# A change to a kernel

A Trainium2 kernel in raw Bass. Each change is traced through the code before it is run; then its result is given, and at the end why.

## The inputs

From the reference program:

~~~python
kernel_name = 'mk_gnn_preln_d2_gnn_r64_96c50f'
~~~

The reference program's inputs, by name, type and shape:

~~~text
x: float32 [50000, 128]
src: int32 [12500]
dst: int32 [12500]
edge_attr_128: float32 [12500, 128]
edge_weight1: float32 [12500, 1]
L0_gnn_W_in: float32 [128, 128]
L0_gnn_b_in: float32 [128]
L0_gnn_Wq: float32 [2, 128, 128]
L0_gnn_bq: float32 [2, 128]
L0_gnn_Wk: float32 [2, 128, 128]
L0_gnn_bk: float32 [2, 128]
L0_gnn_Wv: float32 [2, 128, 128]
L0_gnn_bv: float32 [2, 128]
L0_gnn_We: float32 [2, 1, 128]
L0_gnn_Wskip: float32 [2, 128, 128]
L0_gnn_bskip: float32 [2, 128]
L0_gnn_Wbeta: float32 [2, 384, 1]
L0_gnn_bn_gamma: float32 [2, 128]
L0_gnn_bn_beta: float32 [2, 128]
L1_gnn_u: float32 [64, 128]
L1_gnn_W1a: float32 [256, 256]
L1_gnn_b1a: float32 [256]
L1_gnn_W1b: float32 [256, 128]
L1_gnn_b1b: float32 [128]
L1_gnn_W2a: float32 [384, 256]
L1_gnn_b2a: float32 [256]
L1_gnn_W2b: float32 [256, 128]
L1_gnn_b2b: float32 [128]
~~~

## The kernel

This version passes the check below. Parts that the changes do not touch are left out, as marked.

~~~python
from collections import namedtuple
from contextlib import ExitStack, contextmanager
import concourse.bass as bass
from concourse import mybir
ALU = mybir.AluOpType
ACT = mybir.ActivationFunctionType
F32 = mybir.dt.float32
I32 = mybir.dt.int32
NODES, EDGES, D, HEADS, LAYERS = 50000, 12500, 128, 4, 2
HD = D // HEADS
TILE, TILES = 125, 4
CH = TILE * TILES
NCHUNK, ECHUNK = NODES // CH, EDGES // CH
# ... lines 14 to 22 left out
def made(k):
    return k + AHEAD + 1
def pipeline(eng, n, unroll, stages, peel=0):
    head = max(lag for lag, _ in stages) + peel
    turns = (n - head) // unroll
    def peeled(t):
        for lag, stage in stages:
            if 0 <= t - lag < n:
                stage(t - lag, (t - lag) % unroll, (t - lag) // unroll)
    for t in range(head):
        peeled(t)
    with eng.Fori(0, turns) as i:
        for s in range(unroll):
            for lag, stage in stages:
                d = head + s - lag
                stage(unroll * i + d, d % unroll, i + d // unroll)
    for t in range(head + unroll * turns, n + head - peel):
        peeled(t)
# ... lines 41 to 46 left out
def phase(nc, name, also=()):
# ... lines 48 to 56 left out
    with ExitStack() as ctx:
        yield Group(
            sb=lambda n, s, d=F32: ctx.enter_context(nc.sbuf_tensor(f"{name}_{n}", s, d)),
            ps=lambda n, s=(128, 512): ctx.enter_context(nc.psum_tensor(f"{name}_{n}", list(s), F32)),
            stage=lambda n: sem(n, AHEAD),
            count=lambda n: sem(n),
            loaded=lambda n, u: [sem(f"{n}{s}") for s in range(u)],
            stored=lambda n, u: [sem(f"{n}{s}", 16) for s in range(u)],
# ... lines 65 to 68 left out
def hold(sp, seen, sem, value):
    sp.wait_ge(sem, value)
    sp.sem_inc(seen, 1)
def rows_of(table, row0):
    return table[bass.ds(row0, CH), :].rearrange("(p j) f -> p (j f)", j=TILES)
def cols_of(table, col0, n=CH):
    return table[:, bass.ds(col0, n)]
# ... lines 76 to 84 left out
def flat(buf, q):
    return buf[:, q].rearrange("p j f -> p (j f)")
def tile_cols(t, j, ordered):
    return t[:, j:CH:TILES] if ordered else t[:, j * TILE:(j + 1) * TILE]
def by_tile(ps):
    return ps[:, 0:CH].rearrange("f (j p) -> f j p", j=TILES)
def in_order(t, ordered):
    return t.rearrange("f (p j) -> f j p", j=TILES) if ordered else t.rearrange("f (j p) -> f j p", j=TILES)
def prepare(nc, a, w, scratch, early):
    with phase(nc, "prep") as ph, nc.Block() as block:
        loaded, ones_made, pool_made = ph.count("loaded"), ph.count("ones_made"), ph.count("pool_made")
# ... lines 96 to 112 left out
        def _(sp):
            def load(dst, src):
# ... lines 115 to 136 left out
        def _(act):
            def load(dst, src):
# ... lines 139 to 208 left out
        def _(pe):
            pe.wait_ge(loaded, all_loaded)
            pe.wait_ge(ones_made, 8)
            for l in range(LAYERS):
                last = pe.transpose(ps[:, l * D:(l + 1) * D], w.Wskip[:, l], w.ident[:])
# ... lines 214 to 218 left out
            for h in range(2):
                last = pe.matmul(psg[:, 300 + h:301 + h], w2u[:, h * 128:(h + 1) * 128], ucol[:], start=True, stop=True)
            last.then_inc(pe_made, 1)
def norm_stats(dve, x, st, stats_made):
    for j in range(x.shape[1]):
        last = dve.bn_stats(st[:, j], x[:, j])
    last.then_inc(stats_made, 1)
def norm_aggr(dve, st, mv, stats_seen, aggr_made):
    dve.sem_inc(stats_seen, 1)
    for j in range(st.shape[1]):
        last = dve.bn_aggr(mv[:, j], st[:, j])
# ... lines 230 to 232 left out
def norm_relu(act, xn, x, rstd, nb, sem):
    for j in range(x.shape[1]):
        last = act.activation(xn[:, j], x[:, j], ACT.Relu, bias=nb[:, j:j + 1], scale=rstd[:, j:j + 1])
    last.then_inc(sem, 1)
def to_T(pe, ps, rows, ident, sem):
    for j in range(TILES):
        last = pe.transpose(ps[:, j * TILE:(j + 1) * TILE], rows[:, j], ident[0:TILE, 0:TILE])
    last.then_inc(sem, 1)
def to_rows(pe, ps, t, ident, ordered, sem):
    for j in range(TILES):
        last = pe.transpose(ps[0:TILE, j * D:(j + 1) * D], tile_cols(t, j, ordered), ident[:])
    last.then_inc(sem, 1)
def first_layer_in(nc, a, w, scratch, early, edge):
    U, X, DST, SRC, BY_ACT = 6, 18, 4, 5, (0, 2)
    chunks = NCHUNK + 2 * ECHUNK
    rounds = chunks // U
    with phase(nc, "first", (early.written, early.flagged)) as ph:
        index = ph.sb("index", [TILE, 2, 2, TILES], I32)
        x = ph.sb("x", [TILE, X, TILES, D])
        xn = ph.sb("xn", [TILE, 2, TILES, D])
        st = ph.sb("st", [TILE, 2, TILES, 6])
        mv = ph.sb("mv", [TILE, 2, U * TILES, 2])
        rstd, nb = (ph.sb(n, [TILE, 2, U * TILES]) for n in ("rstd", "nb"))
        ve, half_bits, guess_bits = ph.sb("ve", [TILE, U * TILES]), ph.sb("half_bits", [TILE, U * TILES], I32), ph.sb("guess_bits", [TILE, U * TILES], I32)
        root, part = ph.sb("root", [TILE, 2, U * TILES]), ph.sb("part", [TILE, 2, U * TILES])
        h0, sig = ph.sb("h0", [128, 2, CH]), ph.sb("sig", [128, 2, CH])
        h1, y = ph.sb("h1", [128, DST, CH]), ph.sb("y", [128, SRC, CH])
        cont, ywn = ph.sb("cont", [128, 2, CH]), ph.sb("ywn", [128, CH])
        psT, psW, psX, psZ = ([ph.ps(f"{n}{s}") for s in range(2)] for n in ("psT", "psW", "psX", "psZ"))
        x_loaded = ph.loaded("x_loaded", X)
# ... lines 263 to 286 left out
        with nc.Block() as block:
            @block.sync
            def _(sp):
                ph.start(sp)
                def load(k):
# ... lines 292 to 332 left out
            def _(pool):
                def fetch(k):
# ... lines 335 to 337 left out
                    end, half = (q - 2) // 2, q % 2
# ... lines 339 to 349 left out
            def _(dve):
# ... lines 351 to 356 left out
                def stats(k):
# ... lines 358 to 360 left out
                def aggr(k):
# ... lines 362 to 371 left out
                def newton(i):
                    def step(k):
                        if k % U != U - 1:
                            return
                        s = k // U % 2
                        guess = root[:, i - 1] if i else guess_bits[:].bitcast(F32)
                        after(dve.tensor_tensor(part[:, 0], ve[:], guess, ALU.mult))
                        after(dve.scalar_tensor_tensor(out=part[:, 1], in0=part[:, 0], scalar=-0.5, in1=guess, op0=ALU.mult, op1=ALU.mult))
                        if i == 2:
                            dve.wait_ge(m.xn, made(k - 2 * U))
                        after(dve.scalar_tensor_tensor(out=rstd[:, s] if i == 2 else root[:, i], in0=part[:, 1], scalar=1.5, in1=guess,
                                                       op0=ALU.add, op1=ALU.mult))
                        if i == 2:
                            dve.scalar_tensor_tensor(out=nb[:, s], in0=mv[:, s, :, 0], scalar=-1.0, in1=rstd[:, s],
                                                     op0=ALU.mult, op1=ALU.mult).then_inc(m.nb, 1)
# ... lines 387 to 407 left out
                def ystats(k):
# ... lines 409 to 424 left out
            def _(pe):
                def turn(k):
# ... lines 427 to 443 left out
            def _(act):
                def make_xn(k):
# ... lines 446 to 508 left out
def dense_second(nc, a, w, scratch, edge):
    U = 8
    with phase(nc, "second") as ph:
# ... lines 512 to 516 left out
        sig = ph.sb("sig", [128, 2, CH])
# ... lines 518 to 535 left out
        def edges(stage, unit=4):
            def step(k, q, r):
                if k % unit == 0:
                    c = k // unit
                    stage(c, c % 2, c // 2)
            return step
        with nc.Block() as block:
            @block.sync
            def _(sp):
                ph.start(sp)
                sp.dma_start(src[:], a["src"].rearrange("(p t) -> p t", t=NCHUNK)).then_inc(src_loaded, 16)
                def load(t, q, r):
# ... lines 548 to 614 left out
            def _(dve):
# ... lines 616 to 633 left out
                def ystats(k, q, r):
                    dve.wait_ge(m.y, made(k))
                    dve.bn_stats(w.ystats[:, k * 6:k * 6 + 6], y[:, k % 6]).then_inc(m.ystats, 1)
                def spread(c, s, r):
# ... lines 638 to 662 left out
            def _(pe):
                def turn(k, q, r):
# ... lines 665 to 680 left out
def dense_last(nc, a, w, scratch, out):
    U = 8
    with phase(nc, "last") as ph:
# ... lines 684 to 689 left out
        xn = ph.sb("xn", [TILE, 2, TILES, D])
# ... lines 691 to 693 left out
        rstd = ph.sb("rstd", [TILE, 4, TILES])
        nb = ph.sb("nb", [TILE, 4, TILES])
        g = ph.sb("g", [128, 2, CH])
        hid = ph.sb("hid", [128, 4, 2, CH])
        o = ph.sb("o", [TILE, U, TILES, D])
        psR = [ph.ps(f"psR{s}") for s in range(2)]
        psT, psE = ph.ps("psT"), ph.ps("psE")
        psH = [ph.ps(f"psH{h}") for h in range(2)]
        psO = [ph.ps(f"psO{s}") for s in range(2)]
        y_loaded, x_loaded = ph.loaded("y_loaded", 4), ph.loaded("x_loaded", 4)
# ... lines 704 to 712 left out
        def edges(stage, unit=4):
            def step(k, q, r):
                if q % unit == 0:
                    stage(2 * r + q // unit, q // unit, r)
            return step
        with nc.Block() as block:
            @block.sync
            def _(sp):
                ph.start(sp)
                def load(t, q, r):
# ... lines 723 to 752 left out
            def _(act):
# ... lines 754 to 757 left out
                def make_xn(k, q, r):
                    act.wait_ge(m.nb, made(k))
                    act.wait_ge(m.xT, made(k - 2))
                    norm_relu(act, xn[:, q % 2], x1[:, q], rstd[:, q % 4], nb[:, q % 4], m.xn)
                def make_g(k, q, r):
                    act.wait_ge(m.xT, made(k))
                    act.wait_ge(m.hidden, made(k - 2))
                    act.activation(g[:, q % 2], psT[:, 0:CH], ACT.Identity).then_inc(m.g, 1)
                def make_hid0(k, q, r):
                    act.wait_ge(m.hidden, made(k))
                    act.wait_ge(m.o_ps, made(k - 4))
                    act.activation(hid[:, q % 4, 0], psH[0][:, 0:CH], ACT.Relu, bias=w.b2u[:, 0:1]).then_inc(m.hid0, 1)
                def edges_bn(c, s, r):
                    act.wait_ge(e_loaded[s], 48 * r + 48)
                    act.wait_ge(e.h3, made(c - 2))
                    act.activation(eact[:, s], eyn[:, s], ACT.Relu, bias=w.bn[:, 1:2], scale=w.bn_neg[:]).then_inc(e.bn, 1)
                pipeline(act, NCHUNK, U, [(9, make_hid0), (7, make_g), (5, make_xn), (0, bn), (3, edges(edges_bn))])
            @block.gpsimd
            def _(pool):
                def add_h2(k, q, r):
                    pool.wait_ge(x_loaded[q // 2], 64 * r + 64)
                    pool.wait_ge(m.x1, made(k - 4))
                    pool.tensor_tensor(xh[:, q % 4], xin[:, q], hin[:, q], ALU.add).then_inc(m.xh, 1)
                def make_rstd(k, q, r):
                    pool.wait_ge(m.aggr, made(k))
                    pool.wait_ge(m.xn, made(k - 4))
                    pool.tensor_tensor(ve[:, q % 4], mv[:, q % 4, :, 1], w.eps[0:TILE, 0:TILES], ALU.add).then_inc(m.eps, 1)
                    pool.wait_ge(m.eps, made(k))
                    pool.tensor_tensor(rstd[:, q % 4], ve[:, q % 4], w.power[0:TILE, 0:TILES], ALU.pow).then_inc(m.rstd, 1)
                def add_bias(k, q, r):
# ... lines 788 to 792 left out
            def _(dve):
                def make_x1(k, q, r):
# ... lines 795 to 799 left out
                    dve.tensor_tensor(flat(x1, q), psR[q % 2][0:TILE], flat(xh, q % 4), ALU.add).then_inc(m.x1, 1)
                def stats(k, q, r):
                    dve.wait_ge(m.x1, made(k))
                    dve.wait_ge(m.aggr, made(k - 4))
                    norm_stats(dve, x1[:, q], st[:, q % 4], m.stats)
                def aggr(k, q, r):
                    dve.wait_ge(m.stats, made(k))
                    dve.wait_ge(m.xn, made(k - 4))
                    norm_aggr(dve, st[:, q % 4], mv[:, q % 4], m.seen, m.aggr)
                def bias(k, q, r):
                    dve.wait_ge(m.rstd, made(k))
                    dve.wait_ge(m.xn, made(k - 4))
                    norm_bias(dve, nb[:, q % 4], mv[:, q % 4], rstd[:, q % 4], m.nb)
                def make_hid1(k, q, r):
                    dve.wait_ge(m.hidden, made(k))
                    dve.wait_ge(m.o_ps, made(k - 4))
                    dve.tensor_scalar(hid[:, q % 4, 1], psH[1][:, 0:CH], w.b2u[:, 1:2], 0.0, ALU.add, ALU.max).then_inc(m.hid1, 1)
                def make_o(k, q, r):
# ... lines 818 to 821 left out
                    dve.tensor_tensor(flat(o, q), psO[q % 2][0:TILE], flat(x1b, q), ALU.add).then_inc(m.o, 1)
# ... lines 823 to 826 left out
                def edges_rows(c, s, r):
                    dve.wait_ge(e.turned, made(c))
                    dve.wait_ge(e_stored[s], 32 * r + 16)
                    dve.tensor_tensor(flat(erows, s), psE[0:TILE], flat(exd, s), ALU.add).then_inc(e.rows, 1)
                pipeline(dve, NCHUNK, U, [(4, edges(edges_h3)), (6, edges(edges_rows)), (9, make_hid1), (4, bias), (2, make_x1), (11, make_o), (2, stats), (2, aggr)])
            @block.tensor
            def _(pe):
                def turn(k, q, r):
                    pe.wait_ge(m.bn, made(k))
                    pe.wait_ge(m.x1, made(k - 2))
                    to_rows(pe, psR[q % 2], act1[:, q % 2], w.ident, False, m.turned)
                def turn_back(k, q, r):
                    pe.wait_ge(m.xn, made(k))
                    pe.wait_ge(m.g, made(k - 1))
                    to_T(pe, psT, xn[:, q % 2], w.ident, m.xT)
                def hidden(k, q, r):
                    pe.wait_ge(m.g, made(k))
                    pe.wait_ge(m.hid0, made(k - 1))
                    pe.wait_ge(m.hid1, made(k - 1))
                    for h in range(2):
                        last = pe.matmul(psH[h][:, 0:CH], w.W2a[:, 0, h * 128:(h + 1) * 128], g[:, q % 2], start=True, stop=True)
                    last.then_inc(m.hidden, 1)
                def output(k, q, r):
                    pe.wait_ge(m.hid0, made(k))
                    pe.wait_ge(m.hid1, made(k))
                    pe.wait_ge(m.o, made(k - 2))
                    for j in range(TILES):
                        for h in range(2):
                            last = pe.matmul(psO[q % 2][0:TILE, j * D:(j + 1) * D], tile_cols(hid[:, q % 4, h], j, False), w.W2b[:, h],
                                             start=(h == 0), stop=(h == 1))
                    last.then_inc(m.o_ps, 1)
                def turn_edges(c, s, r):
                    pe.wait_ge(e.h3, made(c))
                    pe.wait_ge(e.rows, made(c - 1))
                    to_rows(pe, psE, eh3[:, s], w.ident, True, e.turned)
# ... lines 862 to 867 stand in the diff
    pool.sem_inc(seen, 1)
    for j in range(TILES):
        pool.indirect_dma_start(rows[:, j], None, table, bass.IndirectOffsetOnAxis(index[:, j:j + 1], 0),
                                bounds_check=table.shape[0] - 1, oob_is_err=False).then_inc(sem, 16)
def scatter_ends(pool, seen, table, rows, index, sem):
    pool.sem_inc(seen, 1)
    for j in range(TILES):
        pool.indirect_dma_start(table, bass.IndirectOffsetOnAxis(index[:, j:j + 1], 0), rows[:, j], None,
                                bounds_check=table.shape[0] - 1, oob_is_err=False).then_inc(sem, 16)
def steps(n, stages):
    for t in range(min(0, min(lag for lag, _ in stages)), n + max(lag for lag, _ in stages)):
        for lag, stage in stages:
            if 0 <= t - lag < n:
                stage(t - lag)
def weight_row(a, k):
    return a["edge_weight1"][k * CH:(k + 1) * CH, :].rearrange("e o -> o e")
def compact_flags(scratch):
    t = scratch.ct[0:1, 0:CH + 1]
    return bass.AP(t.tensor, t.offset, [[CH, ECHUNK], [1, CH + 1]])
# ... lines 887 to 890 left out
def attention(nc, a, w, scratch, l, edge):
    U, C = 4, ECHUNK
    with phase(nc, f"att{l}") as ph:
        hd, hs = edge.hd, edge.hs
        ew = ph.sb("ew", [1, U, CH])
        qs, prod = ph.sb("qs", [128, 2, CH]), ph.sb("prod", [128, 2, CH])
        sel = ph.sb("sel", [128, C, 128])
# ... lines 898 to 901 left out
        fwd, bwd, run, ex, wt = (ph.sb(n, [128, CH]) for n in ("fwd", "bwd", "run", "ex", "wt"))
# ... lines 903 to 905 left out
        vs, pv = qs, prod
        ewb = run_cont[:, :, 0:CH]
        o, sig, dx = (ph.sb(n, [128, 2, CH]) for n in ("o", "sig", "dx"))
        yd = edge.hs
        kj = dx
        bank = [ph.ps(f"bank{i}") for i in range(8)]
        psQ, psK, psS, psT = bank[0:2], bank[2:4], bank[4], bank[5]
        psV, psB = bank[0:2], bank[2:4]
        psX, psZ = [bank[4], bank[6]], [bank[5], bank[7]]
        ew_loaded, ewb_loaded, cont_loaded = (ph.loaded(n, U) for n in ("ew_loaded", "ewb_loaded", "cont_loaded"))
        win_loaded, made_first = ph.count("win_loaded"), ph.count("made_first")
        idx = ph.sb("idx", [TILE, C, TILES], I32)
        idx_loaded, moved = ph.loaded("idx_loaded", U), ph.loaded("moved", U)
        if l == 0:
# ... lines 920 to 927 stand in the diff
        LAST = C - 1
        with nc.Block() as block:
            @block.sync
            def _(sp):
                ph.start(sp)
                sp.wait_ge(made_first, 1)
                for h in range(HEADS):
                    sp.dma_start(cont[32 * h:32 * h + C], compact_flags(scratch)).then_inc(win_loaded, 16)
                def load_index(k):
                    q = k % U
                    if k >= U:
                        hold(sp, ph.seen, idx_loaded[q], 16 * (k // U))
                    sp.dma_start(idx[:, k], index_slot(scratch.src_row if l else scratch.end_index, k * CH)).then_inc(idx_loaded[q], 16)
                def store_hd(k):
                    sp.dma_start(cols_of(scratch.hdT, k * CH), hd[:, k]).then_inc(hd_stored, 16)
                def load_weights_wide(k):
                    q = k % U
                    hold(sp, ph.seen, m.kj, made(k - U))
                    sp.dma_start(ewb[:, q], weight_row(a, k).to_broadcast([128, CH])).then_inc(ewb_loaded[q], 16)
                def load_weight(k):
                    q = k % U
                    hold(sp, ph.seen, m.v, made(k - U))
                    sp.dma_start(ew[:, q], weight_row(a, k)).then_inc(ew_loaded[q], 16)
                def load_cont(k):
                    q = k % U
                    hold(sp, ph.seen, m.yn, made(k - U))
                    if k < U:
                        hold(sp, ph.seen, m.kj, made(LAST))
                    sp.dma_start(run_cont[:, q], cont_window(scratch, k * CH)).then_inc(cont_loaded[q], 16)
                def store_yd(k):
                    hold(sp, ph.seen, m.yn, made(k))
                    sp.dma_start(cols_of(scratch.ydT, k * CH), yd[:, k]).then_inc(yd_stored, 16)
                steps(C, [(0, load_index), (0, load_weights_wide)] + [(0, store_hd)] * l)
                if l == 1:
                    sp.wait_ge(counted, 1)
                    sp.dma_start(scratch.rcnt.rearrange("o (c e) -> (o c) e", e=CH), bwd[0:C]).then_inc(rcnt_stored, 16)
                steps(C, [(0, load_weight), (0, load_cont)] + [(4, store_yd)] * l)
# ... lines 965 to 970 stand in the diff
            def _(pe):
                def turn(k):
                    pe.wait_ge(moved[k % U], 16 * TILES * (k // U + 1))
                    pe.wait_ge(m.hs, made(k - 1))
                    to_T(pe, psT, rows[:, k % U], w.ident, m.xT)
                def query_key(k):
                    s = k % 2
                    if l == 1:
                        pe.wait_ge(m.hs, made(k))
                    pe.wait_ge(m.qs, made(k - 2))
# ... lines 981 to 986 stand in the diff
                def value(k):
                    if k < 2:
                        pe.wait_ge(m.kj, made(LAST))
                        pe.wait_ge(m.qs, made(LAST))
                    pe.wait_ge(ew_loaded[k % U], 16 * (k // U + 1))
                    pe.wait_ge(m.vs, made(k - 2))
                    pe.matmul(psV[k % 2][:, 0:CH], w.Wv[:, l], hs[:, k], start=True, stop=False)
                    pe.matmul(psV[k % 2][:, 0:CH], w.We[:, l], ew[:, k % U], start=False, stop=True).then_inc(m.v, 1)
                def spread(k):
                    pe.wait_ge(m.weight, made(0))
                    pe.wait_ge(m.pv, made(k - 2))
                    pe.matmul(psB[k % 2][:, 0:CH], sel[:, k], wt[:], start=True, stop=True).then_inc(m.spread, 1)
                def skip(k):
                    pe.wait_ge(m.dx, made(k - 2))
                    pe.wait_ge(m.sig, made(k - 2))
                    pe.matmul(psX[k % 2][:, 0:CH], w.Wskip[:, l], hd[:, k], start=True, stop=True)
                    pe.matmul(psZ[k % 2][:, 0:CH], w.gate_h[:, l], hd[:, k], start=True, stop=False).then_inc(m.xz, 1)
# ... lines 1004 to 1010 stand in the diff
                pool.memset(cont[:], 0.0).then_inc(made_first, 1)
                if l == 0:
                    pool.iota(er[:], [[CH, C], [1, TILES], [0, MAPW]], base=NODES, channel_multiplier=TILES).then_inc(made_first, 1)
                    pool.wait_ge(made_first, 2)
                def fetch(k):
                    q = k % U
                    pool.wait_ge(idx_loaded[q], 16 * (k // U) + 16)
                    pool.wait_ge(m.xT, made(k - U))
                    gather(pool, ph.seen, rows[:, q], scratch.h2, idx[:, k], moved[q])
                def scatter(k):
                    q = k % U
                    pool.wait_ge(idx_loaded[q], 16 * (k // U) + 16)
                    scatter_ends(pool, ph.seen, scratch.node_map, er[:, k], idx[:, k], moved[q])
                steps(C, [(0, fetch if l else scatter)])
            @block.scalar
            def _(act):
                def source(k):
                    act.wait_ge(m.xT, made(k))
                    act.activation(by_edge(hs[:, k]), by_tile(psT), ACT.Identity).then_inc(m.hs, 1)
                def query(k):
# ... lines 1031 to 1036 stand in the diff
                    act.activation(vs[:, k % 2], psV[k % 2][:, 0:CH], ACT.Identity, bias=w.bv[:, l:l + 1]).then_inc(m.vs, 1)
                def gate(k):
# ... lines 1039 to 1045 stand in the diff
            @block.vector
            def _(dve):
                n = 0
                def after(ins):
                    nonlocal n
                    n += 1
                    ins.then_inc(compact, 1)
                    dve.wait_ge(compact, n)
                def product(k):
                    s = k % 2
                    dve.wait_ge(ewb_loaded[k % U], 16 * (k // U + 1))
                    dve.wait_ge(m.qk, made(k))
                    dve.scalar_tensor_tensor(out=kj[:, s], in0=ewb[:, k % U], scalar=w.We_col[:, l:l + 1], in1=psK[s][:, 0:CH],
                                             op0=ALU.mult, op1=ALU.add).then_inc(m.kj, 1)
                    dve.wait_ge(m.kj, made(k))
                    dve.wait_ge(m.qs, made(k))
                    dve.wait_ge(m.score, made(k - 2))
                    dve.scalar_tensor_tensor(out=prod[:, s], in0=kj[:, s], scalar=w.bk[:, l:l + 1], in1=qs[:, s],
                                             op0=ALU.add, op1=ALU.mult).then_inc(m.prod, 1)
# ... lines 1065 to 1074 left out
                def prepare(k):
# ... lines 1076 to 1095 left out
                    elif k == 8:
                        dve.tensor_scalar(near_mask[:], near[:], -1.0, BIG, ALU.add, ALU.mult)
                        dve.tensor_scalar(through_mask[:], through[:], -1.0, BIG, ALU.add, ALU.mult)
                        for z, none in ((zmax, -BIG), (zsum, 0.0)):
                            dve.memset(z[:, 0, 31:32], none)
                            last = dve.memset(z[:, 1, 0:1], none)
                        after(last)
                    elif k == 9:
                        after(dve.tensor_tensor(ind[:], w.ident[:, 0:32], w.ident[:, 32:64], ALU.add))
# ... lines 1105 to 1121 left out
                steps(C, [(0, product), (0, prepare)] + [(0, count)] * l)
                score = psS[:, 0:CH]
                dve.wait_ge(m.score, made(LAST))
                if l == 1:
                    dve.wait_ge(rcnt_stored, 16)
                after(dve.tensor_tensor_scan(fwd[:], apart[:, 0:CH], score, -BIG, ALU.add, ALU.max))
# ... lines 1128 to 1132 left out
                dve.tensor_tensor(run[:], score, run[:], ALU.subtract).then_inc(shifted, 1)
# ... lines 1134 to 1142 left out
                dve.tensor_tensor(wt[:], ex[:], bwd[:], ALU.mult).then_inc(m.weight, 1)
                def weigh(k):
                    s = k % 2
                    dve.wait_ge(m.spread, made(k))
                    dve.wait_ge(m.vs, made(k))
                    dve.tensor_tensor(pv[:, s], psB[s][:, 0:CH], vs[:, s], ALU.mult).then_inc(m.pv, 1)
                def total(k):
                    s, q = k % 2, k % U
                    dve.wait_ge(cont_loaded[q], 16 * (k // U + 1))
                    dve.wait_ge(m.gated, made(k - 2))
                    dve.wait_ge(m.pv, made(k))
                    dve.wait_ge(m.o, made(k - 1))
                    dve.tensor_tensor_scan(o[:, s], run_cont[:, q, 0:CH], pv[:, s], o[:, 1 - s, CH - 1:CH] if k else 0.0,
                                           ALU.mult, ALU.add).then_inc(m.o, 1)
                def combine(k):
                    s, q = k % 2, k % U
                    dve.wait_ge(m.xz, made(k))
                    dve.wait_ge(m.o, made(k))
                    dve.scalar_tensor_tensor(out=dx[:, s], in0=psX[s][:, 0:CH], scalar=w.bskip[:, l:l + 1], in1=o[:, s],
                                             op0=ALU.add, op1=ALU.subtract).then_inc(m.dx, 1)
                    dve.wait_ge(m.sig, made(k))
                    dve.wait_ge(m.dx, made(k))
                    dve.tensor_tensor(dx[:, s], sig[:, s], dx[:, s], ALU.mult).then_inc(m.gx, 1)
                    dve.wait_ge(m.gx, made(k))
                    dve.tensor_tensor(dx[:, s], dx[:, s], o[:, s], ALU.add).then_inc(m.y, 1)
                    dve.wait_ge(m.y, made(k))
                    dve.scalar_tensor_tensor(out=yd[:, k], in0=run_cont[:, q, 1:CH + 1], scalar=-1.0, in1=dx[:, s], op0=ALU.add, op1=ALU.mult).then_inc(m.yn, 1)
                    dve.wait_ge(m.yn, made(k))
                    dve.bn_stats(w.ends[:, k * 6:k * 6 + 6], yd[:, k]).then_inc(m.ystats, 1)
                steps(C, [(0, weigh), (0, total), (1, combine)])
def edge_last(nc, a, w, scratch, out):
    U = 4
    N2 = 2 * TILES
    with phase(nc, "elast") as ph:
# ... lines 1177 to 1192 stand in the diff
        psT = [ph.ps(f"psT{s}") for s in range(2)]
# ... lines 1194 to 1203 stand in the diff
        with nc.Block() as block:
            @block.sync
            def _(sp):
                ph.start(sp)
                def load(k, q, r):
                    hold(sp, ph.seen, m.stats, made(k - U))
                    sp.dma_start(si[:, q], index_slot(scratch.src_row, k * CH)).then_inc(idx_loaded[q], 16)
                    hold(sp, ph.seen, m.xb, made(k - U))
# ... lines 1212 to 1219 stand in the diff
                    sp.dma_start(rcnt[:, q], run_row(scratch.rcnt, k * CH)).then_inc(run_loaded[q], 16)
                def load_ends(k, q, r):
# ... lines 1222 to 1228 stand in the diff
                    pool.wait_ge(idx_loaded[q], 16 * r + 16)
                    pool.wait_ge(m.xn, made(k - U))
                    gather(pool, ph.seen, x[:, q, TILES:N2], scratch.x1, si[:, q], moved[q])
                def place(k, q, r):
# ... lines 1233 to 1239 stand in the diff
            def _(dve):
                dve.memset(tot[:, 1, CH - 1:CH], 0.0).then_inc(m.init, 1)
                dve.wait_ge(m.init, made(0))
                def stats(k, q, r):
                    dve.wait_ge(moved[q], per * r + per)
                    dve.wait_ge(x_loaded[q], 16 * r + 16)
                    dve.wait_ge(m.aggr, made(k - U))
                    norm_stats(dve, x[:, q], st[:, q], m.stats)
                def aggr(k, q, r):
                    dve.wait_ge(m.stats, made(k))
                    dve.wait_ge(m.xn, made(k - U))
                    norm_aggr(dve, st[:, q], mv[:, q], m.aggr_seen, m.aggr)
                def bias(k, q, r):
                    dve.wait_ge(m.sd, made(k))
                    dve.wait_ge(m.xn, made(k - U))
# ... lines 1255 to 1264 stand in the diff
                    dve.tensor_tensor(xb[:, q], x[:, q, 0:TILES], w.b2b[:].rearrange("p (o f) -> p o f", o=1).to_broadcast([TILE, TILES, D]), ALU.add).then_inc(m.xb, 1)
                def total(k, q, r):
                    s = q % 2
                    dve.wait_ge(m.msg, made(k))
                    dve.wait_ge(m.tot, made(k - 1))
                    dve.wait_ge(run_loaded[q], 32 * r + 32)
# ... lines 1271 to 1277 stand in the diff
                    dve.tensor_scalar(hid2[:, q % 2, 1], psG[1][:, 0:CH], w.b2u[:, 1:2], 0.0, ALU.add, ALU.max).then_inc(m.hid21, 1)
                def output(k, q, r):
                    dve.wait_ge(m.o_ps, made(k))
                    dve.wait_ge(m.xb, made(k))
# ... lines 1282 to 1293 stand in the diff
                    last.then_inc(m.xT, 1)
                def message(k, q, r):
                    pe.wait_ge(m.hid0, made(k))
                    pe.wait_ge(m.hid1, made(k))
                    pe.wait_ge(m.msg, made(k - 1))
                    pe.matmul(psM[:, 0:CH], w.W1b[:, 0], hid[:, q % 2, 0], start=True, stop=False)
                    pe.matmul(psM[:, 0:CH], w.W1b[:, 1], hid[:, q % 2, 1], start=False, stop=True).then_inc(m.psm, 1)
                def output(k, q, r):
                    pe.wait_ge(m.hid20, made(k))
                    pe.wait_ge(m.hid21, made(k))
# ... lines 1304 to 1325 stand in the diff
                    pe.wait_ge(m.hid20, made(k - 1))
                    pe.wait_ge(m.hid21, made(k - 1))
                    for h in range(2):
# ... lines 1329 to 1335 stand in the diff
                    act.wait_ge(m.aggr, made(k))
                    act.wait_ge(m.xn, made(k - U))
                    act.activation(sd[:, q], mv[:, q, :, 1], ACT.Sqrt, bias=w.eps[0:TILE, 0:1]).then_inc(m.sd, 1)
                def make_xn(k, q, r):
                    act.wait_ge(m.nb, made(k))
                    act.wait_ge(m.xT, made(k - 2))
                    norm_relu(act, xn[:, q % 2], x[:, q], rstd[:, q], nb[:, q], m.xn)
# ... lines 1343 to 1367 stand in the diff
        ct=dram("ct", (1, EDGES + 1)), rcnt=dram("rcnt", (1, EDGES)), end_index=dram("end_index", (EDGES,), I32),
        node_map=dram("node_map", (NODES, MAPW), I32),
        src_row=dram("src_row", (EDGES,), I32),
        hT=dram("hT", (128, NODES)), yT=dram("yT", (128, NODES)),
# ... lines 1372 to 1378 stand in the diff
        w = Group(
            W_in=sb("W_in", [128, D]), Wq=sb("Wq", [128, L, D]), Wk=sb("Wk", [128, L, D]), Wv=sb("Wv", [128, L, D]),
            Wskip=sb("Wskip", [128, L, D]), We=sb("We", [1, L, D]), We_col=sb("We_col", [128, L]), gate_h=sb("gate_h", [128, L, D]),
            gate_out=sb("gate_out", [128, L, D]), heads=sb("heads", [128, D + 32]), blocks=sb("blocks", [128, D]), ident=sb("ident", [128, 128]),
            W1a=sb("W1a", [128, 2, 256]), W1b=sb("W1b", [128, 2, D]), W2a=sb("W2a", [128, 2, 256]),
            W2b=sb("W2b", [128, 2, D]), b_in=sb("b_in", [128, 1]), bq=sb("bq", [128, L]), bk=sb("bk", [128, L]),
            bv=sb("bv", [128, L]), bskip=sb("bskip", [128, L]), gamma=sb("gamma", [128, L]), beta=sb("beta", [128, L]),
            gate_b=sb("gate_b", [128, L]), gate_bh=sb("gate_bh", [128, L]), b1a=sb("b1a", [128, 2]),
            b1b=sb("b1b", [128, 1]), b2u=sb("b2u", [128, 2]), b2b=sb("b2b", [TILE, D]),
            power=sb("power", [128, 2 * TILES]), eps=sb("eps", [128, 2 * TILES]), two=sb("two", [128, 1]),
            ystats=sb("ystats", [128, 6 * NCHUNK]), ends=sb("ends", [128, 6 * ECHUNK]), wends=sb("wends", [128, 6 * ECHUNK]),
            bn=sb("bn", [128, 2]), bn_neg=sb("bn_neg", [128, 1]))
        with ExitStack() as resident:
            kept = lambda n, s, d=F32: resident.enter_context(nc.sbuf_tensor(n, s, d))
            edge = Group(hd=kept("hd", [128, ECHUNK, CH]), hs=kept("hs", [128, ECHUNK, CH]))
            map_words = edge.hd[0:TILE, MAP0:ECHUNK].rearrange("p c e -> p (c e)")[:, 0:NODES // TILE * MAPW].bitcast(I32)
            with ExitStack() as opening:
                opened = lambda n, s, d: opening.enter_context(nc.sbuf_tensor(n, s, d))
                early = Group(cont=opened("flags", [ECHUNK, CH + 1], F32), endi=opened("endi", [ECHUNK, CH], I32),
# ... lines 1398 to 1408 left out
_INS = ['x', 'src', 'dst', 'edge_attr_128', 'edge_weight1', 'L0_gnn_W_in', 'L0_gnn_b_in', 'L0_gnn_Wq', 'L0_gnn_bq',
# ... lines 1410 to 1426 left out
~~~

## The check

Each version is built for the chip and then run in the instruction-level simulator with its race detector on. The run must end, and the outputs must be finite and agree with the reference within bounds. A version can fail by a data race, a semaphore race, a deadlock, NaN or inf, wrong values, a read of memory that it has not written, or a refusal by the build. The simulator fills memory that was never written with NaN and refuses most reads of bytes that still belong to an earlier tile. The race detector takes semaphore waits and drains, with what follows from them, as order. Queue order serves between TensorE's matmuls and transposes, except in the row-tile case below; on another engine it does not order a compute instruction's write after an earlier compute instruction's read, whatever the distance. It also counts as data races, when nothing orders them, two engines on one PSUM bank and 32-partition quadrant, reads included; two matmuls from different row tiles of one tiling mode into one bank and quadrant; and two Pool instructions in which different Q7 cores both read or both write the same 16 partitions, the cores being counted from each operand's start partition. A wait on an engine's compute instruction covers its earlier compute instructions. Most reads of SBUF or PSUM bytes last written under another tensor's name are refused, padding included.

## Change 1, to the kernel above

~~~diff
--- before.py
+++ after.py
@@ -862,6 +862,10 @@
                 pipeline(pe, NCHUNK, U, [(5, edges(turn_edges)), (1, turn), (8, hidden), (6, turn_back), (10, output)])
 def by_edge(t):
     return t.rearrange("f (p j) -> f j p", j=TILES)
+def by_row(t):
+    return t.rearrange("f (p j) -> f p j", j=TILES)
+def from_edge(t):
+    return t.rearrange("f (j p) -> f p j", j=TILES)
 def index_slot(table, e0):
     return table[bass.ds(e0, CH)].rearrange("(p j) -> p j", j=TILES)
 def gather(pool, seen, rows, table, index, sem):
@@ -920,8 +924,12 @@
             er = ph.sb("er", [TILE, C, TILES, MAPW], I32)
         else:
             rows = ph.sb("rows", [TILE, U, TILES, D])
+            eT, eh = wt, (o, sig)
+            ea = ph.sb("ea", [TILE, 2, TILES, D])
+            ea_loaded, eh_stored = ph.loaded("ea_loaded", 2), ph.stored("eh_stored", 2)
+            psA, psP = bank[6], bank[7]
         hd_stored, yd_stored = ph.count("hd_stored"), ph.count("yd_stored")
-        names = "xT hs qk qs kj prod score weight spread v vs pv o xz gated sig dx gx y yn ystats"
+        names = "eaT eT eh0 eh1 attr0 attr1 xT hs qk qs kj prod score weight spread v vs pv o xz gated sig dx gx y yn ystats"
         m = Group(**{n: ph.stage(n + "_made") for n in names.split()})
         compact, shifted, exps_made = (ph.count(n) for n in ("compact_step", "shifted", "exps_made"))
         counted, rcnt_stored = ph.count("counted"), ph.count("rcnt_stored")
@@ -965,6 +973,8 @@
                 for q in range(U):
                     sp.wait_ge(moved[q], 16 * TILES * len(range(q, C, U)))
                 if l == 1:
+                    for s in range(2):
+                        sp.wait_ge(eh_stored[s], 16 + 32 * len(range(s, C, 2)))
                     sp.wait_ge(hd_stored, 16 * C)
                     sp.wait_ge(yd_stored, 16 * C)
             @block.tensor
@@ -981,6 +991,16 @@
                     pe.wait_ge(m.kj, made(k - 2))
                     pe.matmul(psQ[s][:, 0:CH], w.Wq[:, l], hd[:, k], start=True, stop=True)
                     pe.matmul(psK[s][:, 0:CH], w.Wk[:, l], hs[:, k], start=True, stop=True).then_inc(m.qk, 1)
+                def turn_attr(k):
+                    pe.wait_ge(ea_loaded[k % 2], 16 * (k // 2 + 1))
+                    pe.wait_ge(m.eT, made(k - 1))
+                    to_T(pe, psA, ea[:, k % 2], w.ident, m.eaT)
+                def attr_part(h):
+                    def step(k):
+                        pe.wait_ge(m.eT, made(k))
+                        pe.wait_ge(m.eh1 if h == 0 else m.eh0, made(k - 1 + h))
+                        pe.matmul(psP[:, 0:CH], w.W1a[:, 1, h * 128:(h + 1) * 128], eT[:], start=True, stop=True).then_inc(m.attr1 if h else m.attr0, 1)
+                    return step
                 def score(k):
                     pe.wait_ge(m.prod, made(k))
                     pe.matmul(psS[:, 0:CH], w.heads[:, 31 - k:159 - k], prod[:, k % 2], start=(k == 0), stop=(k == LAST)).then_inc(m.score, 1)
@@ -1004,7 +1024,10 @@
                 def gate(k):
                     pe.wait_ge(m.o, made(k))
                     pe.matmul(psZ[k % 2][:, 0:CH], w.gate_out[:, l], o[:, k % 2], start=False, stop=True).then_inc(m.gated, 1)
-                steps(C, [(0, turn)] * l + [(l, query_key), (l + 1, score)])
+                if l == 1:
+                    steps(C, [(0, turn), (0, turn_attr), (1, attr_part(0)), (1, query_key), (1, attr_part(1)), (2, score)])
+                else:
+                    steps(C, [(0, query_key), (1, score)])
                 steps(C, [(0, value), (0, spread), (1, skip), (1, gate)])
             @block.gpsimd
             def _(pool):
@@ -1031,6 +1054,23 @@
                     act.wait_ge(m.qk, made(k))
                     act.wait_ge(m.prod, made(k - 2))
                     act.activation(qs[:, k % 2], psQ[k % 2][:, 0:CH], ACT.Identity, bias=w.bq[:, l:l + 1]).then_inc(m.qs, 1)
+                def attr_T(k):
+                    act.wait_ge(m.eaT, made(k))
+                    act.wait_ge(m.attr1, made(k - 1))
+                    act.activation(eT[:], psA[:, 0:CH], ACT.Identity).then_inc(m.eT, 1)
+                def load_attr(k):
+                    hold(act, ph.seen, m.eaT, made(k - 2))
+                    act.dma_start(flat(ea, k % 2), rows_of(a["edge_attr_128"], k * CH)).then_inc(ea_loaded[k % 2], 16)
+                def store_attr(k):
+                    hold(act, ph.seen, m.eh1, made(k))
+                    for h in range(2):
+                        act.dma_start(cols_of(scratch.ehT[h], k * CH), eh[h][:, k % 2]).then_inc(eh_stored[k % 2], 16)
+                def attr_out(h):
+                    def step(k):
+                        act.wait_ge(m.attr1 if h else m.attr0, made(k))
+                        act.wait_ge(eh_stored[k % 2], 32 * (k // 2) + 16)
+                        act.activation(eh[h][:, k % 2], psP[:, 0:CH], ACT.Identity, bias=w.b1a[:, h:h + 1]).then_inc(m.eh1 if h else m.eh0, 1)
+                    return step
                 def value(k):
                     act.wait_ge(m.v, made(k))
                     act.wait_ge(m.pv, made(k - 2))
@@ -1039,7 +1079,10 @@
                     act.wait_ge(m.gated, made(k))
                     act.wait_ge(m.gx, made(k - 2))
                     act.activation(sig[:, k % 2], psZ[k % 2][:, 0:CH], ACT.Sigmoid, bias=w.gate_b[:, l:l + 1]).then_inc(m.sig, 1)
-                steps(C, [(0, source)] * l + [(l, query)])
+                if l == 1:
+                    steps(C, [(0, source), (1, attr_out(0)), (1, query), (1, attr_out(1)), (1, store_attr), (0, attr_T), (-2, load_attr)])
+                else:
+                    steps(C, [(0, query)])
                 act.wait_ge(shifted, 1)
                 act.activation(ex[:], run[:], ACT.Exp).then_inc(exps_made, 1)
                 steps(C, [(0, value), (1, gate)])
@@ -1177,16 +1220,15 @@
         si, ends = (ph.sb(n, [TILE, U, TILES], I32) for n in ("si", "ends"))
         x = ph.sb("x", [TILE, U, N2, D])
         xb = ph.sb("xb", [TILE, U, TILES, D])
-        ea = ph.sb("ea", [TILE, U, TILES, D])
+        eh = ph.sb("eh", [128, U, 2, CH])
         xn = ph.sb("xn", [TILE, 2, N2, D])
         st = ph.sb("st", [TILE, U, N2, 6])
         mv = ph.sb("mv", [TILE, U, N2, 2])
         sd = ph.sb("sd", [TILE, U, N2])
         rstd, nb = ph.sb("rstd", [TILE, U, N2]), ph.sb("nb", [TILE, U, N2])
         g = ph.sb("g", [128, U, 2, CH])
-        eT = ph.sb("eT", [128, 2, CH])
         cont, rcnt = ph.sb("cont", [128, U, CH]), ph.sb("rcnt", [128, U, CH])
-        hid, hid2 = ph.sb("hid", [128, 2, 2, CH]), ph.sb("hid2", [128, 2, 2, CH])
+        pre, hid, hid2 = ph.sb("pre", [128, 2, 2, CH]), ph.sb("hid", [128, 2, 2, CH]), ph.sb("hid2", [128, 2, 2, CH])
         msg, tot = (ph.sb(n, [128, 2, CH]) for n in ("msg", "tot"))
         mean = ph.sb("mean", [128, 2, CH])
         o = ph.sb("o", [TILE, U, TILES, D])
@@ -1194,10 +1236,10 @@
         psH = [ph.ps(f"psH{s}") for s in range(2)]
         psG = [ph.ps(f"psG{s}") for s in range(2)]
         psM, psO = ph.ps("psM"), ph.ps("psO")
-        idx_loaded, ends_loaded, x_loaded, ea_loaded, run_loaded = (
-            ph.loaded(n, U) for n in ("idx_loaded", "ends_loaded", "x_loaded", "ea_loaded", "run_loaded"))
+        idx_loaded, ends_loaded, x_loaded, eh_loaded, run_loaded = (
+            ph.loaded(n, U) for n in ("idx_loaded", "ends_loaded", "x_loaded", "eh_loaded", "run_loaded"))
         moved, placed = ph.loaded("moved", U), ph.loaded("placed", U)
-        names = ("xb stats aggr_seen aggr sd rstd nb xn xT g eaT eT hid0 hid1 hidden psm msg tot mean "
+        names = ("xb stats aggr_seen aggr sd rstd nb xn xT g pre0 pre1 hid0 hid1 hidden psm msg tot mean "
                  "hidden2 hid20 hid21 o_ps o init")
         m = Group(**{n: ph.stage(n + "_made") for n in names.split()})
         per = 16 * TILES
@@ -1212,8 +1254,9 @@
                     hold(sp, ph.seen, m.xn, made(k - U))
                     sp.dma_start(x[:, q, 0:TILES].rearrange("p j f -> p (j f)"), rows_of(scratch.x1, NODES + k * CH)).then_inc(x_loaded[q], 16)
                 def load_attr(k, q, r):
-                    hold(sp, ph.seen, m.eaT, made(k - U))
-                    sp.dma_start(flat(ea, q), rows_of(a["edge_attr_128"], k * CH)).then_inc(ea_loaded[q], 16)
+                    hold(sp, ph.seen, m.pre1, made(k - U))
+                    for h in range(2):
+                        sp.dma_start(eh[:, q, h], cols_of(scratch.ehT[h], k * CH)).then_inc(eh_loaded[q], 16)
                 def load_run(k, q, r):
                     hold(sp, ph.seen, m.mean, made(k - U))
                     sp.dma_start(cont[:, q], run_row(scratch.ct, k * CH)).then_inc(run_loaded[q], 16)
@@ -1222,7 +1265,7 @@
                     if not (isinstance(r, int) and r == 0):
                         hold(sp, ph.seen, placed[q], per * r)
                     sp.dma_start(ends[:, q], index_slot(scratch.end_index, k * CH)).then_inc(ends_loaded[q], 16)
-                pipeline(sp, ECHUNK, U, [(0, load), (1, load_attr), (2, load_run), (5, load_ends)], peel=U)
+                pipeline(sp, ECHUNK, U, [(0, load), (1, load_attr), (3, load_run), (6, load_ends)], peel=U)
             @block.gpsimd
             def _(pool):
                 def fetch(k, q, r):
@@ -1233,7 +1276,7 @@
                     pool.wait_ge(ends_loaded[q], 16 * r + 16)
                     pool.wait_ge(m.o, made(k))
                     scatter_ends(pool, ph.seen, out, o[:, q], ends[:, q], placed[q])
-                pipeline(pool, ECHUNK, U, [(0, fetch), (7, place)], peel=U)
+                pipeline(pool, ECHUNK, U, [(0, fetch), (8, place)], peel=U)
                 for q in range(U):
                     pool.wait_ge(placed[q], per * len(range(q, ECHUNK, U)))
             @block.vector
@@ -1255,10 +1298,13 @@
                     dve.reciprocal(rstd[:, q], sd[:, q]).then_inc(m.rstd, 1)
                     dve.wait_ge(m.rstd, made(k))
                     norm_bias(dve, nb[:, q], mv[:, q], rstd[:, q], m.nb)
-                def half(k, q, r):
+                def add_attr(k, q, r):
                     dve.wait_ge(m.hidden, made(k))
-                    dve.wait_ge(m.psm, made(k - 2))
-                    dve.tensor_scalar(hid[:, q % 2, 1], psH[1][:, 0:CH], w.b1a[:, 1:2], 0.0, ALU.add, ALU.max).then_inc(m.hid1, 1)
+                    dve.wait_ge(eh_loaded[q], 32 * r + 32)
+                    dve.wait_ge(m.hid0, made(k - 2))
+                    dve.tensor_tensor(pre[:, q % 2, 0], psH[0][:, 0:CH], eh[:, q, 0], ALU.add).then_inc(m.pre0, 1)
+                    dve.wait_ge(m.hid1, made(k - 2))
+                    dve.tensor_tensor(pre[:, q % 2, 1], psH[1][:, 0:CH], eh[:, q, 1], ALU.add).then_inc(m.pre1, 1)
                 def add_bias(k, q, r):
                     dve.wait_ge(x_loaded[q], 16 * r + 16)
                     dve.wait_ge(m.o, made(k - U))
@@ -1271,7 +1317,7 @@
                     dve.tensor_tensor_scan(tot[:, s], cont[:, q], msg[:, s], tot[:, 1 - s, CH - 1:CH], ALU.mult, ALU.add).then_inc(m.tot, 1)
                     dve.wait_ge(m.tot, made(k))
                     dve.wait_ge(m.hidden2, made(k - 2))
-                    dve.tensor_tensor(mean[:, s], tot[:, s], rcnt[:, q], ALU.mult).then_inc(m.mean, 1)
+                    dve.tensor_tensor(from_edge(mean[:, s]), by_row(tot[:, s]), by_row(rcnt[:, q]), ALU.mult).then_inc(m.mean, 1)
                 def half2(k, q, r):
                     dve.wait_ge(m.hidden2, made(k))
                     dve.wait_ge(m.o_ps, made(k - 2))
@@ -1282,12 +1328,12 @@
                     if not (isinstance(r, int) and r == 0):
                         dve.wait_ge(placed[q], per * r)
                     dve.tensor_tensor(flat(o, q), psO[0:TILE], flat(xb, q), ALU.add).then_inc(m.o, 1)
-                pipeline(dve, ECHUNK, U, [(2, bias), (0, stats), (0, aggr), (6, output), (3, add_bias), (4, total), (5, half2), (3, half)], peel=U)
+                pipeline(dve, ECHUNK, U, [(2, bias), (0, stats), (0, aggr), (7, output), (3, add_bias), (5, total), (6, half2), (3, add_attr)], peel=U)
             @block.tensor
             def _(pe):
                 def turn(k, q, r):
                     pe.wait_ge(m.xn, made(k))
-                    pe.wait_ge(m.eT, made(k - 1))
+                    pe.wait_ge(m.g, made(k - 1))
                     for j in range(TILES):
                         for s in range(2):
                             last = pe.transpose(psT[s][:, j * TILE:(j + 1) * TILE], xn[:, q % 2, s * TILES + j], w.ident[0:TILE, 0:TILE])
@@ -1304,22 +1350,15 @@
                     pe.wait_ge(m.o, made(k - 1))
                     for j in range(TILES):
                         for h in range(2):
-                            last = pe.matmul(psO[0:TILE, j * D:(j + 1) * D], tile_cols(hid2[:, q % 2, h], j, True), w.W2b[:, h],
+                            last = pe.matmul(psO[0:TILE, j * D:(j + 1) * D], tile_cols(hid2[:, q % 2, h], j, False), w.W2b[:, h],
                                              start=(h == 0), stop=(h == 1))
                     last.then_inc(m.o_ps, 1)
-                def turn_attr(k, q, r):
-                    pe.wait_ge(ea_loaded[q], 16 * r + 16)
+                def hidden(k, q, r):
                     pe.wait_ge(m.g, made(k))
-                    for j in range(TILES):
-                        last = pe.transpose(psT[0][:, j * TILE:(j + 1) * TILE], ea[:, q, j], w.ident[0:TILE, 0:TILE])
-                    last.then_inc(m.eaT, 1)
-                def hidden(k, q, r):
-                    pe.wait_ge(m.eT, made(k))
-                    pe.wait_ge(m.hid0, made(k - 1))
-                    pe.wait_ge(m.hid1, made(k - 1))
+                    pe.wait_ge(m.pre0, made(k - 1))
+                    pe.wait_ge(m.pre1, made(k - 1))
                     for h in range(2):
-                        pe.matmul(psH[h][:, 0:CH], w.W1a[:, 0, h * 128:(h + 1) * 128], g[:, q, 1], start=True, stop=False)
-                        last = pe.matmul(psH[h][:, 0:CH], w.W1a[:, 1, h * 128:(h + 1) * 128], eT[:, q % 2], start=False, stop=True)
+                        last = pe.matmul(psH[h][:, 0:CH], w.W1a[:, 0, h * 128:(h + 1) * 128], g[:, q, 1], start=True, stop=True)
                     last.then_inc(m.hidden, 1)
                 def hidden2(k, q, r):
                     pe.wait_ge(m.mean, made(k))
@@ -1329,7 +1368,7 @@
                         pe.matmul(psG[h][:, 0:CH], w.W2a[:, 0, h * 128:(h + 1) * 128], g[:, q, 0], start=True, stop=False)
                         last = pe.matmul(psG[h][:, 0:CH], w.W2a[:, 1, h * 128:(h + 1) * 128], mean[:, q % 2], start=False, stop=True)
                     last.then_inc(m.hidden2, 1)
-                pipeline(pe, ECHUNK, U, [(3, turn), (6, output), (4, message), (3, turn_attr), (5, hidden2), (3, hidden)])
+                pipeline(pe, ECHUNK, U, [(3, turn), (7, output), (5, message), (6, hidden2), (3, hidden)])
             @block.scalar
             def _(act):
                 def deviation(k, q, r):
@@ -1343,25 +1382,23 @@
                 def make_g(k, q, r):
                     act.wait_ge(m.xT, made(k))
                     act.wait_ge(m.hidden2, made(k - U))
-                    act.activation(by_edge(g[:, q, 0]), by_tile(psT[0]), ACT.Identity)
-                    act.activation(by_edge(g[:, q, 1]), by_tile(psT[1]), ACT.Identity).then_inc(m.g, 1)
+                    act.activation(g[:, q, 0], psT[0][:, 0:CH], ACT.Identity)
+                    act.activation(g[:, q, 1], psT[1][:, 0:CH], ACT.Identity).then_inc(m.g, 1)
                 def make_msg(k, q, r):
                     act.wait_ge(m.psm, made(k))
                     act.wait_ge(m.tot, made(k - 2))
-                    act.activation(msg[:, q % 2], psM[:, 0:CH], ACT.Identity, bias=w.b1b[:, 0:1]).then_inc(m.msg, 1)
-                def make_eT(k, q, r):
-                    act.wait_ge(m.eaT, made(k))
-                    act.wait_ge(m.hidden, made(k - 2))
-                    act.activation(by_edge(eT[:, q % 2]), by_tile(psT[0]), ACT.Identity).then_inc(m.eT, 1)
-                def half(k, q, r):
-                    act.wait_ge(m.hidden, made(k))
+                    act.activation(by_edge(msg[:, q % 2]), by_tile(psM), ACT.Identity, bias=w.b1b[:, 0:1]).then_inc(m.msg, 1)
+                def halves(k, q, r):
+                    act.wait_ge(m.pre0, made(k))
                     act.wait_ge(m.psm, made(k - 2))
-                    act.activation(hid[:, q % 2, 0], psH[0][:, 0:CH], ACT.Relu, bias=w.b1a[:, 0:1]).then_inc(m.hid0, 1)
+                    act.activation(hid[:, q % 2, 0], pre[:, q % 2, 0], ACT.Relu).then_inc(m.hid0, 1)
+                    act.wait_ge(m.pre1, made(k))
+                    act.activation(hid[:, q % 2, 1], pre[:, q % 2, 1], ACT.Relu).then_inc(m.hid1, 1)
                 def half2(k, q, r):
                     act.wait_ge(m.hidden2, made(k))
                     act.wait_ge(m.o_ps, made(k - 2))
                     act.activation(hid2[:, q % 2, 0], psG[0][:, 0:CH], ACT.Relu, bias=w.b2u[:, 0:1]).then_inc(m.hid20, 1)
-                pipeline(act, ECHUNK, U, [(3, make_g), (2, make_xn), (4, make_msg), (3, make_eT), (5, half2), (3, half), (1, deviation)])
+                pipeline(act, ECHUNK, U, [(3, make_g), (2, make_xn), (5, make_msg), (6, half2), (3, halves), (1, deviation)])
 def program(nc, a, out):
     dram = lambda n, s, d=F32: nc.dram_tensor(n, s, d, kind="Internal").ap()
     scratch = Group(
@@ -1372,7 +1409,7 @@
         h2=dram("h2_rows", (NODES + EDGES, D)), x1=dram("x1_rows", (NODES + EDGES, D)),
         xd=dram("xd_rows", (EDGES, D)), x1d=dram("x1d_rows", (EDGES, D)),
         hdT=dram("hdT", (128, EDGES)), ydT=dram("ydT", (128, EDGES)),
-        ywT=dram("ywT", (128, EDGES)))
+        ywT=dram("ywT", (128, EDGES)), ehT=[dram(f"ehT{h}", (128, EDGES)) for h in range(2)])
     with ExitStack() as ctx:
         sb = lambda n, s, d=F32: ctx.enter_context(nc.sbuf_tensor(n, s, d))
         L = LAYERS
~~~

### Trace

1. The diff, hunk by hunk.
 - Two views are added: `by_row` and `from_edge`.
 - In `attention`, l = 1: `eT = wt`, `eh = (o, sig)`, new `ea`, semaphores `ea_loaded` and `eh_stored`, `psA` = bank 6, `psP` = bank 7, six new stage names.
 - SP end: waits on `eh_stored`.
 - PE: `turn_attr`, `attr_part(0/1)` and a new `steps` list.
 - ACT: `attr_T`, `load_attr`, `store_attr`, `attr_out` and a new `steps` list.
 - `edge_last` buffers: `ea` and `eT` go; `eh` and `pre` come.
 - `edge_last` SP loads `eh` from `ehT`; lags move in every pipeline.
 - DVE `half` becomes `add_attr`; `mean` is written reordered; PE loses `turn_attr`; ACT `halves` replaces `make_eT` and `half`.
 - `scratch.ehT` is added.

2. Does the new l = 1 loop of `attention` deadlock? C = 25, LAST = 24. At t = -2, -1 ACT issues `load_attr(0)` and `load_attr(1)`; `made(-2)` and `made(-1)` are met by the start value AHEAD. At t PE runs turn(t), turn_attr(t), attr0(t-1), query_key(t-1), attr1(t-1), score(t-2). ACT runs source(t), attr_out0(t-1), query(t-1), attr_out1(t-1), store(t-1), attr_T(t), load_attr(t+2). At t = 1, PE turn_attr(1) wants eT(0), made by ACT at t = 0. attr0(0) wants eT(0) and eh1(-1). attr1(0) wants eh0(0), which ACT makes after source(1), whose xT(1) came first on PE. attr_T(1) wants eaT(1) and attr1(0), both already issued by PE. No cycle; t = 12 has the same shape, and at t = 25 only the lag-1 and lag-2 stages are left.

3. Banks 6 and 7 in that loop. `psA` is rewritten after `pe.wait_ge(m.eT, made(k - 1))`, so ACT's read is over. In `psP`, attr0(k) waits eh1(k-1) and attr1(k) waits eh0(k). After the loop, PE `skip(1)` writes `psX[1]` = bank 6 and `psZ[1]` = bank 7. The preceding `pe.wait_ge(m.weight, made(0))` in `spread(0)` follows DVE's product with `ex`, made by ACT after attr_out1(24). The final dependency of `wt` on the Exp lies partly in omitted DVE lines, but `ex` is the operand of that product. No bank conflict is shown.

4. `eT = wt`. DVE writes `wt` after `dve.wait_ge(m.score, made(LAST))`. Score(24) is at t = 26 on PE, while attr1(24) is at t = 25, so that wait covers the last reads of `eT`. Closed for the printed users; omitted DVE lines might use `wt` too, and nothing is claimed for them.

5. `eh = (o, sig)`. Each has two slots. ACT writes slot k % 2 and `store_attr(k)` starts two DMAs reading `o[:, k % 2]` and `sig[:, k % 2]`, each adding 16 to `eh_stored[k % 2]`. Is a slot reused only after its store has landed? Within the loop, `act.wait_ge(eh_stored[k % 2], 32 * (k // 2) + 16)`: for k = 2 the level is 48 = 16 + 32, the store of k = 0. For k = 24 it is 400 = 16 + 12·32, the stores of k = 0 to 22. Closed inside the loop.

6. Who waits for the stores of k = 23 and k = 24? Slot 0 must reach 16 + 32·13 = 432 and slot 1 must reach 16 + 32·12 = 400. The only wait with those levels is SP's `sp.wait_ge(eh_stored[s], 16 + 32 * len(range(s, C, 2)))`, at the end of SP's stream. SP increments nothing after it in the printed code that DVE or ACT awaits in this block.

7. What overwrites `o` and `sig` afterwards? DVE `total(0)` writes `o[:, 0]` by `tensor_tensor_scan`. Its waits are `cont_loaded[0]`, `m.gated` at made(-2), `m.pv` at made(0) and `m.o` at made(-1). `m.pv` leads to `spread` and `vs`; `vs` leads to ACT's value(0), after ACT had issued the store of k = 24. That proves the store was issued, not that its read of SBUF finished: the Trainium skill's DMA page gives the completion semaphore as the ordering a kernel author has. `cont_loaded` comes from SP's `load_cont`, before SP's `eh_stored` waits, and it counts other DMAs.

8. Could an omitted line wait? `eh_stored` is a new name introduced by this diff, and omitted lines are unchanged, so none can name it. No other semaphore counts these stores. `ph.seen` is raised by `hold` before the DMA is issued, so it says nothing of completion.

9. The same for `sig`: ACT `gate(0)` writes `sig[:, 0]` after `m.gated` made(0) and `m.gx` made(-2). ACT itself issued the DMA reading `sig[:, 0]`, yet its later activation is not ordered after that DMA's read by issue order. Slot 1 behaves the same: store 23 against `total(1)` and `gate(1)`. The long Exp and scan section probably lets the DMAs land first in time, but the detector counts only waits and drains. This is an unordered read and write of the same SBUF bytes.

10. `edge_last` order of columns. `eh` holds attributes tile-major (j, p), since `attr_T` copies `psA` straight. `g` is now tile-major too, so `add_attr` adds like to like. `by_edge(msg)` from `by_tile(psM)` restores edge order for the scan; `from_edge(mean)` returns to tile order, and `tile_cols(..., False)` matches it. Values agree.

11. `edge_last` waits. `eh_loaded` rises 32 per trip and `add_attr` waits 32·r + 32; reload holds on pre1(k-4), the last reader. `pre` slots wait hid0(k-2) and hid1(k-2); `psH` is rewritten after pre0(k-1) and pre1(k-1). Removing `make_eT` also drops the second use of `psT[0]`, so `turn` waiting g(k-1) suffices.

12. `edge_last` cycle: at t, PE hidden(t-3) needs ACT make_g(t-3), first in ACT's turn, which needs PE turn(t-3), first in PE's turn. DVE total(t-5) needs make_msg(t-5), which needs message(t-5), ahead of hidden2 on PE. hidden2(t-6) needs mean(t-6), from DVE's turn t-1. add_attr(t-3) then feeds halves(t-3). No cycle.

13. Ranking: the one fault found is the missing order between the last two chunks' stores of `o` and `sig` and the writes that reuse them in `total` and `gate` of layer 1. It is independent of the schedule, since no wait chain exists, and it is met before `edge_last` runs. The forecast is a report of a data race on `o` or `sig`.

Verdict before the run: it fails with a data race (chance of passing: 6 in 100).

### Result

The version failed with a data race.

~~~text
RaceCondition: Single-core race (core 0)
WRITE(att1_o) without proper synchronization with prior op READ(att1_o) that updates att1_eh_stored0 to 416, but this WRITE only waited on att1_eh_stored0 >= 400 since its last clear or decrement (644 increments before that are not counted). The prior op is SDMA packets on HWDGE queue of Activation (qActDynamicHW) engines 0,1,2,3,4,5,6,7,8,9,10,11,12,13,14,15 (#91 on engine 0).
Prior Instruction I-20501 : ACT DMACopy out=[dt.float32@ehT0_set+12000:[[12500, 128], [1, 500]]] in=[dt.float32@att1_o_set:[[1000, 128], [1, 500]]] queue=qActDynamicHW mode=Copy oob_is_err=True cce_op=AluOpType.bypass single_packet=False ant_dge_precooked=True  update:S[att1_eh_stored0]+=16
Current Instruction I-20963 : DVE TensorScalarPtr wait:S[att1_o_made]>=20 out=[dt.float32@att1_o_set:[[1000, 128], [1, 500]]] in=[dt.float32@att1_run_cont_set:[[2004, 128], [1, 500]], 0, dt.float32@att1_prod_set:[[1000, 128], [1, 500]]] op0=AluOpType.mult reverse0=False op1=AluOpType.add reverse1=False apply_transpose=False is_tensor_scalar_addr=False is_scalar_tensor_tensor=True is_tensor_tensor_scan=True negate_second_output=False  update:S[att1_o_made]++1
~~~

## Trying a fix

Steps 6, 7 and 9 found it. `total(0)` writes `o[:, 0]`; the chunk 24 store of `eh[0]` raises `att1_eh_stored0` to 416, while only 400, from `attr_out`, is inherited. Both slots need final levels, 432 and 400, before DVE's last loop; `gate` inherits them through `m.o` and `m.gated`.

~~~diff
--- before.py
+++ after.py
@@ -1213,4 +1213,7 @@
                     dve.wait_ge(m.yn, made(k))
                     dve.bn_stats(w.ends[:, k * 6:k * 6 + 6], yd[:, k]).then_inc(m.ystats, 1)
+                if l == 1:
+                    for s in range(2):
+                        dve.wait_ge(eh_stored[s], 16 + 32 * len(range(s, C, 2)))
                 steps(C, [(0, weigh), (0, total), (1, combine)])
 def edge_last(nc, a, w, scratch, out):
~~~

DVE now waits for 16 + 32·13 = 432 and 16 + 32·12 = 400, the totals after both halves of every store, before it rewrites `o`. PE's `gate` waits for `m.o`, so ACT's write of `sig` follows too. ACT issues all stores before its wait for `shifted`, so no cycle appears, and no buffer or semaphore is added. The remaining risk is a second fault in `edge_last`, which the first run had not reached; its printed waits and column orders hold when recounted. Chance of passing: 88 in 100.

The patched version passed the check.

The run confirms that levels 432 and 400, awaited by DVE, remove the reported race, and no later fault appears in the simulator; the patched version was not run on a chip. It cures the fault and keeps the whole change. It gives up a possible overlap of the last stores with `weigh(0)`, which writes only `pv`. `total(k)` for `k < 2`, with its own slot's level, is another place to mend.

## Why change 1 failed

The deciding rule is from the Trainium skill's DMA page: the completion semaphore is the ordering an author has, and the full increment means that the data has landed. Before the change no printed DMA read `o` or `sig` in this phase, so the engines' stage semaphores sufficed.

On a chip a late store could put attention values into `ehT`; how often is not run.

The trace in hindsight. Steps 6 and 7 decided it, and they hold: only SP waits for the last stores' levels, and `total(0)` has no chain to either. The first result settles `o`, slot 0. The `sig` pair of step 9 and the slot 1 pairs were not named by the message; they are likely real, and the patched version has none of them, since its added DVE wait orders both. Its pass also settles, in the simulator, the deadlock, bank and column-order doubts of steps 2 to 4 and 10 to 12, including the left-out DVE lines that step 4 could not close.

To carry over. When a change lends a buffer to a DMA store from SP or ACT in one loop and compute of a later loop rewrites it, check that the later writer is ordered after the last stores' full count, by its own wait or through a chain of waits, since a wait inside the loop for the slot's earlier stores does not cover the last ones and one at the end of another engine's stream orders no write in that later loop.
